# A change to a kernel

A Trainium2 kernel in raw Bass. Each change is traced through the code before it is run; then its result is given, and at the end why.

## The inputs

From the reference program:

~~~python
kernel_name = 'mk_gnn_preln_d2_gnn_r8_59b4fa'
~~~

The reference program's inputs, by name, type and shape:

~~~text
x: float32 [6250, 128]
src: int32 [106250]
dst: int32 [106250]
edge_type_16: int32 [106250]
L0_gnn_W1: float32 [128, 128]
L0_gnn_b1: float32 [128]
L0_gnn_W2: float32 [128, 128]
L0_gnn_b2: float32 [128]
L1_gnn_edge_emb_W: float32 [16, 32]
L1_gnn_msg_W: float32 [128, 160]
L1_gnn_msg_b: float32 [128]
L1_gnn_upd_W: float32 [128, 128]
L1_gnn_upd_b: float32 [128]
L1_gnn_ln_g: float32 [128]
L1_gnn_ln_b: float32 [128]
~~~

## The kernel

This version passes the check below. Parts that the changes do not touch are left out, as marked.

~~~python
import concourse.bass as bass
from concourse import mybir
from contextlib import ExitStack
from collections import namedtuple
P = 128
C = 8
GE = C * P
GROUPS_STEP = 4
STEPS_MAIN = 13
BLOCK_C = GROUPS_STEP * C
GROUPS = 2 * STEPS_MAIN * GROUPS_STEP
Early = namedtuple("Early", "start v blocks groups first")
def gnn_program(nc, N, x, src, dst, first_dst, etype_cols, etype, W1T, b1, W2T, b2, embT, msgWT, msg_b,
# ... lines 14 to 18 left out
    i32 = mybir.dt.int32
# ... lines 20 to 22 left out
    F = x.shape[1]
    TILES = x.shape[0] // P
    SPILL = 3
# ... lines 26 to 28 left out
    B = STEPS_MAIN
    NB = (B + 4, B + 4, B + 2)
    STORED = NB[2]
    OFF = (0, NB[0], NB[0] + NB[1])
    SORTED = max(NB)
    EXTRA = SORTED - B
    FIRST = tuple(n * GROUPS_STEP for n in NB)
    NG = tuple(GROUPS - f for f in FIRST)
    GOFF = (0, NG[0], NG[0] + NG[1])
    FIRST_GROUP = B * GROUPS_STEP
    BLOCK_COLS = SORTED * BLOCK_C
    WIN_G, WIN_B = P, 2 * P
    WINDOWS = TILES + 1
    COLS = WINDOWS * P + P
    UNITS = []
    while sum(map(len, UNITS)) < BUCKETS:
        at = sum(map(len, UNITS))
        UNITS.append(range(at, at + (7 if len(UNITS) < 4 else 6)))
    U, J = len(UNITS), 7
    assert sum(map(len, UNITS)) == BUCKETS and U % 2 == 0
    assert BLOCK_C == 32 and TILES == 49
    assert N + WIN_G <= COLS and N - 1 + WIN_B <= COLS
# ... lines 51 to 57 stand in the diff
    PAIRS_FROM = min(FIRST) * C
    NEAR_SLOTS, RING, WIDES = 3, 4, 3
    PAIR_UNITS = []
    while sum(map(len, PAIR_UNITS)) < BUCKETS:
        at = sum(map(len, PAIR_UNITS))
        PAIR_UNITS.append(range(at, at + (4 if len(PAIR_UNITS) < 4 else 3)))
    PAIR = 2 * U
    PAIRED = NB[1] // 2 * PAIR
# ... lines 66 to 69 left out
    with ctx:
        begins = {}
        def sb(name, shape, dt=fp32):
            begins[name] = -(-nc.sbuf_base // 32) * 32
            return ctx.enter_context(nc.sbuf_tensor(name, shape, dt))
        def placed(name, shape, dt, within, at):
            return nc.alloc_sbuf_tensor_at(name, shape, dt, offset=begins[within] + at)
        def sem(name):
            return ctx.enter_context(nc.semaphore(name))
# ... lines 79 to 92 left out
        base_all = sb("base_all", [P, GROUPS], i32)
        rel = sb("rel", [P, GROUPS * C])
        far = sb("far", [P, GROUPS * C])
        dst_all = sb("dst_all", [P, GROUPS * C], i32)
# ... lines 97 to 105 left out
        rel_last = sb("rel_last", [P, EXTRA * BLOCK_C])
# ... lines 107 to 114 left out
        columns_b = sb("columns_b", [P, P], bf16)
# ... lines 116 to 122 left out
        ones = sb("ones", [P, P])
        ones_b = sb("ones_b", [P, P], bf16)
        ident = sb("ident", [P, P])
# ... lines 126 to 129 left out
        wm = sb("wm", [P, F])
# ... lines 131 to 137 stand in the diff
        g_all = sb("g_all", [P, F])
# ... lines 139 to 143 left out
        hot = [sb(f"hot{s}", [P, C, P]) for s in range(2)]
        hot_b = [h[:, :, :].rearrange("p c f -> p (c f)").bitcast(bf16)[:, 0:GE].rearrange("p (c f) -> p c f", f=P)
                 for h in hot]
# ... lines 147 to 149 left out
        NEAR_IN = 4 * len(PAIR_UNITS[0]) * WIN_B
        type_f = placed("type_f", [P, K3, F], fp32, "src_in_all", NEAR_IN)
# ... lines 152 to 163 stand in the diff
        htab2 = placed("htab2", [P, TILES, 2, F], fp32r, "htab", 0)
        BEYOND = TILES * 8 * F - (begins["region_a"] - begins["htab"])
        stats = sb("stats", [P, TILES, 6])
        mean = sb("mean", [P, TILES])
        var = sb("var", [P, TILES])
# ... lines 169 to 175 stand in the diff
            n = 1
# ... lines 177 to 185 left out
            def take(shape, dt=fp32, size=4):
                a, at[0] = carve(region, at[0], shape, dt, size)
                return a
            return take
        take = carver(region_a)
# ... lines 191 to 193 left out
        BC = BLOCK_C
        code_i = take([P, 3 * BUCKETS], i32)
        code_f = take([P, 2, BUCKETS])
        code_T = take([BUCKETS, 2 * P], bf16, 2)
# ... lines 198 to 207 stand in the diff
        near_wide.append(placed(f"near_wide{WIDES - 1}", [P, 4, WIN_B], fp32r, "rows_all", 8 * GE))
        assert BEYOND + (RING - 1) * NEAR_IN <= 4 * 6300 and 8 * GE + 16 * WIN_B <= 4 * C * K3 * F
        assert begins["dst_all"] + 16 * (WIDES - 1) * WIN_B <= begins["first_tile"]
# ... lines 211 to 217 left out
        spilled = [placed("spilled0", [P, SPILL, 2, F], fp32r, "rel", 0),
                   placed("spilled1", [P, SPILL - 1, 2, F], fp32r, "rank1", 0),
# ... lines 220 to 225 stand in the diff
        assert 2 * WIDE + 3 * MESSAGES <= 4 * 6300 and 8 * GE + MESSAGES <= 4 * C * K3 * F
        assert WIDE <= 4 * (GROUPS * C) + 10 * BLOCK_COLS
        take = carver(region_a)
# ... lines 229 to 232 left out
        take = carver(region_a)
        h_t, r_t, o_t = ([take([P, wide, F]) for _ in range(4)] for _ in range(3))
        region_b = sb("region_b", [P, 6528])
        take = carver(region_b)
        BC, T = BLOCK_C, TILES
        TP = T + T % 2
        earlier = take([P, BC, TP], fp16, 2)
        same = take([P, BC, BC], fp16, 2)
        up_to = take([P, BC, BC], fp16, 2)
# ... lines 242 to 248 stand in the diff
        h_u = [take([P, n, F]) for _ in range(STEPS) for _, n in HALVES]
        take = carver(region_b)
# ... lines 251 to 257 left out
        take = carver(region_b)
# ... lines 259 to 263 left out
# ... lines 264 to 277 stand in the diff
        message_ps = [banks[:, 4 + 2 * s:6 + 2 * s, :].rearrange("p b (t f) -> p (b t) f", f=F) for s in range(2)]
        post_ps = [banks[:, 4 + k, :].rearrange("p (t f) -> p t f", f=F) for k in range(4)]
        turn_ps = [banks[:, k, :] for k in range(2)]
        y_ps = [banks[:, 2 + k, :].rearrange("p (t f) -> p t f", f=F) for k in range(2)]
        degree_ps = banks[:, 2, 128:128 + T]
# ... lines 283 to 293 left out
        weights_in = sem("weights_in")
        consts = sem("consts")
        cleared = sem("cleared")
        dve_step = sem("dve_step")
# ... lines 298 to 300 left out
# ... lines 301 to 307 stand in the diff
        types_done = sem("types_done")
        pre_ready = sems("pre_ready", 4)
# ... lines 310 to 317 stand in the diff
        unit_picked = sem("unit_picked")
        unit_summed = sem("unit_summed")
        slots_read = sem("slots_read")
# ... lines 321 to 323 left out
        near_stored = sems("near_stored", NEAR_SLOTS)
# ... lines 325 to 334 left out
# ... lines 335 to 342 stand in the diff
        code_T_done = sem("code_T_done")
        code_T_ready = sem("code_T_ready")
# ... lines 345 to 354 left out
        fb_added = sem("fb_added")
# ... lines 356 to 362 stand in the diff
# ... lines 363 to 374 left out
# ... lines 375 to 381 stand in the diff
# ... lines 382 to 387 left out
        h_ready = sems("h_ready", 2)
# ... lines 389 to 400 left out
# ... lines 401 to 408 stand in the diff
# ... lines 409 to 423 left out
            def done(self, ins):
                ins.then_inc(dve_step, 1)
                self.n += 1
            def wait(self):
                self.eng.wait_ge(dve_step, self.base + self.n)
# ... lines 429 to 438 left out
        def tiles_of(v):
            i, h = UNITS_POST[v]
            return range(i * STEP + HALVES[h][0], i * STEP + sum(HALVES[h]))
        def in_unit(v):
            return slice(tiles_of(v)[0], tiles_of(v)[-1] + 1)
        def nodes_of(t):
            return slice(t * P, (t + 1) * P)
# ... lines 446 to 454 left out
        class Group:
            def __init__(self, layer, k):
                self.k, self.n, self.g = k, GOFF[layer] + k, FIRST[layer] + k
                self.slot, self.ring = self.n % 2, self.n % 4
                self.done = self.n // 4 + 1
            def two_before(self):
                return (self.n - 2) % 4, (self.n - 2) // 4 + 1
# ... lines 462 to 545 left out
        def wide_piece(n, h):
            size, to = piece_tiles(n, h)[1], 1 if n >= PAIRED else 2
            return near_wide[(2 * n + h) % WIDES][:, 0:size * to, :].rearrange("p (j b) f -> p j b f", b=to)
        def near_stores(k):
            return 16 * len(range(k, NB[0] * U, NEAR_SLOTS))
        AGAIN = (0, 21, 12)
# ... lines 552 to 556 left out
        def _(sp):
# ... lines 558 to 560 left out
            sp.dma_start(far[:, 0:BLOCK_COLS].bitcast(i32), etype_cols[:, 0:BLOCK_COLS]).then_inc(edges_in, 16)
# ... lines 562 to 564 left out
            for to, w in ((w1, W1T), (w2, W2T), (wm, msgWT[0:F, :]), (wt, msgWT[F:F + ETD, :]), (wu, updWT)):
# ... lines 566 to 574 stand in the diff
            def store_codes(b, n):
                sp.wait_ge(code_T_ready, n)
# ... lines 577 to 657 left out
            for layer in range(LAYERS):
# ... lines 659 to 685 left out
                if layer == 1:
                    sp.wait_ge(code_T_stored, 32 * STORED)
                    sp.wait_ge(edges_in, EDGE_LOADS + 32)
                    sp.wait_ge(near_widened, 2 * NB[1] * U)
                    for u in range(2):
# ... lines 691 to 698 stand in the diff
# ... lines 699 to 763 left out
        def _(pool):
# ... lines 765 to 774 left out
            nc.gpsimd.memset(ones_b[:, :], 1.0).then_inc(consts, 1)
            nc.gpsimd.memset(eps[:, :], EPS).then_inc(consts, 1)
# ... lines 777 to 802 stand in the diff
                        pool.wait_ge(y_stored[k], 16 * len(range(k, NV, 2)))
                    return
                for h in range(2):
                    pool.wait_ge(stored[h], 16 * STEPS * (layer + 1))
# ... lines 807 to 830 left out
            for layer in range(LAYERS):
                to = rows_f if layer else rows
                for k in range(NG[layer]):
# ... lines 834 to 839 left out
                    if this.n >= 2:
                        ring, done = this.two_before()
                        pool.wait_ge(summed[ring], done)
                    gather(layer, to[this.slot], src_all[:, this.g * C:(this.g + 1) * C], gathered[this.ring])
                    if layer == 2:
# ... lines 845 to 854 stand in the diff
# ... lines 855 to 870 left out
        def _(act):
# ... lines 872 to 882 left out
            def first_parts(i, h, layer, what, value):
                what.then_inc(h_ready[h], 1)
                act.wait_ge(h_ready[h], i * 2 + (layer * 2 * STEPS + 1))
                nc.scalar.activation(htab[:, tiles(i, h), part(0)], value[h], ACT.Copy).then_inc(h_ready[h], 1)
            x_tiles = lambda j, t: xres[:, t, :]
            def make_rows():
                act.wait_ge(code_T_stored, 32 * STORED)
                for k in range(NEAR_SLOTS):
# ... lines 891 to 901 stand in the diff
                        nc.scalar.activation(htab2[:, in_unit(v - 1), 0, :], h_u[v - 1],
                                             ACT.Copy).then_inc(first_part, 1)
# ... lines 904 to 1112 left out
        def _(pe):
            def mm(to, left, right, start=True, stop=True):
                return nc.tensor.matmul(to, left, right, start=start, stop=stop)
            def window_sum(layer, s):
# ... lines 1117 to 1123 left out
                                  (c, k) == (0, 0), (c, k) == (C - 1, K3 - 1))
# ... lines 1125 to 1135 stand in the diff
                return last
# ... lines 1137 to 1146 left out
            def sort_turn(n):
                pe.wait_ge(consts, CONSTS)
                pe.wait_ge(code_f_ready, n)
# ... lines 1150 to 1168 stand in the diff
                u, slot = n % U, n % 3
# ... lines 1170 to 1247 left out
            for layer in range(LAYERS):
# ... lines 1249 to 1306 left out
                def step(b, first):
# ... lines 1308 to 1312 left out
                    for u in range(U):
# ... lines 1314 to 1325 left out
                        if layer == 2:
                            picked_unit(c, u, b * U + u)
# ... lines 1328 to 1350 stand in the diff
                            pe.wait_ge(msgs_ready[k % 4], k // 4 + 1)
# ... lines 1352 to 1360 stand in the diff
                                pe.wait_ge(block_added, OFF[2] + EARLY[2][i].blocks)
                            for j, t in enumerate(half_tiles(i, half)):
                                last = mm(spare_ps[j], agg[:, nodes_of(t)], wu[:, :])
                        last.then_inc(summed[this.ring], 1)
# ... lines 1365 to 1370 stand in the diff
# ... lines 1371 to 1420 left out
                if layer == 1:
                    for i in range(NE[1], NV):
                        unit_products(1, i, post_ps[i - NE[1]]).then_inc(products_done, 1)
                    for s in range(NE[1], NV + 1):
# ... lines 1425 to 1430 left out
                        if s > NE[1]:
                            i = s - 1
                            pe.wait_ge(turn_read, i + 1)
# ... lines 1434 to 1453 stand in the diff
            V = nc.vector
            def chained(*instructions):
                for make in instructions:
                    steps.done(make())
                    steps.wait()
# ... lines 1459 to 1546 left out
            def of_pairs(to, numbers, pairs, op):
                n, size = to.shape[1], to.shape[2]
                return V.tensor_tensor(twos(to), twos(numbers), pairs.unsqueeze(2).broadcast_to([P, n, size // 2, 2]), op)
# ... lines 1550 to 1568 left out
            def sort_ranks(b):
                for to, from_, at, n in ((earlier, earlier, 26, 24), (earlier, same, 0, 16), (earlier, earlier, 14, 12)):
                    steps.wait()
# ... lines 1572 to 1597 stand in the diff
                pair = lambda a: a.unsqueeze(2).broadcast_to([P, BC, 2])
# ... lines 1599 to 1707 left out
# ... lines 1708 to 1714 stand in the diff
# ... lines 1715 to 1971 left out
# ... lines 1972 to 1978 stand in the diff
                        dve.wait_ge(group_added, groups)
                    if blocks:
                        dve.wait_ge(block_added, blocks)
# ... lines 1982 to 1998 stand in the diff
# ... lines 1999 to 2002 left out
# ... lines 2003 to 2019 stand in the diff
# ... lines 2020 to 2045 left out
                    def group_hot(k):
# ... lines 2047 to 2052 left out
                        if layer == 2 and k > 0:
                            before = Group(layer, k - 1)
                            dve.wait_ge(hot_ready[before.ring], before.done)
                        made = of_pairs((hot_b[this.slot], hot[this.slot], hot_narrow)[layer][:, :, :], every(columns_b, C),
                                        rel_pairs[:, at:at + C, :], ALU.is_equal)
                        if layer == 2:
# ... lines 2059 to 2069 stand in the diff
                        dve.wait_ge(types_done, k + 1)
                        V.tensor_tensor(rows_f[this.slot], type_ps, rows_f[this.slot], ALU.add).then_inc(pre_ready[k % 4], 1)
                    def sort_step(u):
                        if u == 0:
                            if b == 0:
                                sort_own()
# ... lines 2076 to 2082 stand in the diff
                            if b < STORED:
                                sort_turned(b, b + 1, 32 * b if b else None)
                            if b + 2 < SORTED:
# ... lines 2086 to 2099 stand in the diff
                                sort_same(b + 2, 0)
                        elif u == 6 and b + 2 < SORTED:
                            sort_same(b + 2, 1)
                            sort_own()
                        elif u == 7 and b + 2 < SORTED:
                            sort_ranks(b + 2)
                        if b == NB[0] - 1 and u >= 3:
                            far_edges(u - 3)
                    def copy_spills(pair):
                        if pair == 0:
# ... lines 2110 to 2125 left out
                    for u in range(U):
# ... lines 2127 to 2159 left out
                        elif layer == 0 and u == add_at and not first:
# ... lines 2161 to 2168 stand in the diff
                            if at in (16, 17):
# ... lines 2170 to 2181 left out
                if layer == 0:
# ... lines 2183 to 2196 stand in the diff
                        dve.wait_ge(fallback_prepared, 2)
                    def fb_group(g, first):
                        V.tensor_copy(fb_idx_cols[:, :], src_all[:, bass.ds(g * C, C)]).then_inc(fb_idx, 1)
# ... lines 2200 to 2209 left out
                        def fb_window(w, first):
# ... lines 2211 to 2218 left out
                            V.tensor_single_scalar(far_w[:, :], far_w[:, :], float(-P), op=ALU.add).then_inc(fb_added, 1)
                            dve.wait_ge(fb_summed, at)
# ... lines 2221 to 2227 stand in the diff
                    loop(dve, GROUPS, fb_group)
                    dve.wait_ge(fb_added, (layer + 1) * ADDS * GROUPS)
# ... lines 2230 to 2232 left out
                    elif layer == 2:
                        last_again()
# ... lines 2235 to 2254 stand in the diff
                        if s < NV:
# ... lines 2256 to 2288 left out
    N, F = a["x"].shape
# ... lines 2290 to 2299 left out
    blocks = GROUPS // 2
# ... lines 2301 to 2321 left out
~~~

## The check

Each version is built for the chip and then run in the instruction-level simulator with its race detector on. The run must end, and the outputs must be finite and agree with the reference within bounds. A version can fail by a data race, a semaphore race, a deadlock, NaN or inf, wrong values, a read of memory that it has not written, or a refusal by the build. The simulator fills memory that was never written with NaN and refuses most reads of bytes that still belong to an earlier tile.

## Change 1, to the kernel above

~~~diff
--- before.py
+++ after.py
@@ -51,7 +51,13 @@
     HALVES = ((0, 4), (4, 3))
     STEP = 7
     DIGIT = 16
-    assert WIN_B == DIGIT * DIGIT
+    HIGHS = WIN_B // DIGIT + 2
+    COUNTS = [[]] + [[range(b * GROUPS_STEP, (b + 1) * GROUPS_STEP)] for b in range(NB[0] - 1)]
+    COUNTS[-1].append(range(FIRST[0] - GROUPS_STEP, FIRST[0]))
+    for g in range(FIRST[0], GROUPS):
+        COUNTS[1 + (g - FIRST[0]) // 3].append(range(g, g + 1))
+    COUNTS_BEFORE = [sum(map(len, COUNTS[:b])) for b in range(NB[0] + 1)]
+    assert max(map(len, COUNTS)) <= GROUPS_STEP and COLS % DIGIT == 0 and N // DIGIT + HIGHS <= COLS // DIGIT
     STEPS = TILES // STEP
     EPS = 1e-5
     K3 = 3
@@ -131,7 +137,7 @@
         wt = sb("wt", [ETD, F])
         wu = sb("wu", [P, F])
         emb = sb("emb", [ETD, P // TYPES, TYPES])
-        b1_row = sb("b1_row", [P, F])
+        b1_all = sb("b1_all", [P, F])
         b2_all = sb("b2_all", [P, F])
         msg_all = sb("msg_all", [P, F])
         upd_all = sb("upd_all", [P, F])
@@ -152,12 +158,9 @@
         type_p = placed("type_p", [P, K3, F], bf16, "src_in_all", NEAR_IN + 4 * K3 * F)
         assert NEAR_IN + 6 * K3 * F <= 8 * J * P
         hot_end = hot[0][:, C // 2:C, :].rearrange("p c f -> p (c f)").bitcast(bf16)
-        halves_of_hot = hot[1][:, C // 2:C, :].rearrange("p c f -> p (c f)").bitcast(bf16)
-        hot_half = [halves_of_hot[:, s * GE // 2:(s + 1) * GE // 2].rearrange("p (c f) -> p c f", f=P) for s in range(2)]
         from_hot = [h[:, :].rearrange("p (j f) -> p j f", f=P) for h in (*src_hot, hot_end[:, 0:J * P])]
         agg = sb("agg", [P, COLS])
         x_or_cnt = sb("x_or_cnt", [P, COLS])
-        cnt = x_or_cnt[:, :]
         xres = x_or_cnt[:, 0:TILES * F].rearrange("p (t f) -> p t f", f=F)
         htab = sb("htab", [P, TILES, K3 * F], bf16)
         region_a = sb("region_a", [P, 6300])
@@ -169,7 +172,7 @@
         std = sb("std", [P, TILES])
         rinv = sb("rinv", [P, TILES])
         has = sb("has", [P, TILES])
-        count_rows = sb("count_rows", [TILES, P])
+        deg = sb("deg", [P, WINDOWS])
         rstd = [sb(f"rstd{k}", [P, TILES]) for k in range(3)]
         nmr = [sb(f"nmr{k}", [P, TILES]) for k in range(3)]
         def carve(region, at, shape, dt, size):
@@ -198,10 +201,7 @@
         sort_small = take([P, 4, BC])
         split_codes = [take([P, 2 * BC, 2], fp16, 2) for _ in range(2)]
         slot_pairs = take([P, BC, 2], fp16, 2)
-        rel_i = take([P, 3, BC], i32)
-        digit_pairs = take([P, 2 * BC, 2], bf16, 2)
-        digit_hot = take([P, 2 * BC, DIGIT], bf16, 2)
-        spread = take([DIGIT, DIGIT, DIGIT])
+        take_low = placed("take_low", [DIGIT, DIGIT // 2, P], fp32, "region_a", (4 * 6300 - 4 * DIGIT // 2 * P) // 32 * 32)
         near_in = [placed(f"near_in{k}", [P, NEAR_IN // 2], bf16, "region_a", BEYOND + k * NEAR_IN) for k in range(RING - 1)]
         near_in.append(placed(f"near_in{RING - 1}", [P, NEAR_IN // 2], bf16, "src_in_all", 0))
         near_wide = [placed(f"near_wide{k}", [P, 4, WIN_B], fp32r, "dst_all", 16 * k * WIN_B) for k in range(WIDES - 1)]
@@ -220,6 +220,13 @@
                    placed("spilled2", [P, 1, 2, F], fp32r, "rel_last", 0)]
         assert begins["far_block"] == begins["rel_last"] + 4 * EXTRA * BLOCK_C
         assert 8 * SPILL * F <= 4 * GROUPS * C and 8 * (SPILL - 1) * F <= 4 * BLOCK_COLS and 8 * F <= 8 * EXTRA * BLOCK_C
+        count2 = placed("count2", [DIGIT, COLS // DIGIT], fp32, "x_or_cnt", 0)
+        digits = placed("digits", [P, GROUPS, 2, C, 2], bf16, "x_or_cnt", 2048)
+        dst_high = placed("dst_high", [P, GROUPS, C], i32, "x_or_cnt", 2048 + 64 * GROUPS)
+        dst_low = placed("dst_low", [P, GROUPS, C], i32, "x_or_cnt", 2048 + 96 * GROUPS)
+        base_high = placed("base_high", [P, GROUPS], i32, "x_or_cnt", 2048 + 128 * GROUPS)
+        block_high = placed("block_high", [P, GROUPS], i32, "x_or_cnt", 2048 + 132 * GROUPS)
+        digit_hot = placed("digit_hot", [P, 2 * GROUPS_STEP * 2 * C, HIGHS], bf16, "x_or_cnt", 2048 + 136 * GROUPS)
         types_wide = placed("types_wide", [GROUPS, GE], i32, "x_or_cnt", 0)
         types_row = placed("types_row", [GROUPS, GE], bf16, "rank1", 0)
         assert 2 * GE <= 4 * BLOCK_COLS
@@ -242,7 +249,6 @@
         before_row = take([P, TP], fp16, 2)
         tile_by_col = take([P, BC, TP], fp16, 2)
         tile_row = take([P, TP], fp16, 2)
-        digit_mask = take([DIGIT, DIGIT, DIGIT], bf16, 2)
         coded = take([P, BC, 2 * BUCKETS], fp16, 2)
         slot_hot = take([P, BC, P], fp16, 2)
         take = carver(region_b)
@@ -264,14 +270,14 @@
         all_w = limits[:, 0, 0:C]
         banks = ctx.enter_context(nc.psum_tensor("banks", [P, 8, 512], fp32))
         sum_ps = [banks[:, 0, 2 * s * P:(2 * s + 1) * P] for s in range(2)]
-        cnt_ps = [banks[:, 0, (2 * s + 1) * P:(2 * s + 2) * P] for s in range(2)]
+        count_ps = banks[:, 0, P:P + 1]
         bsum_ps = [[banks[:, k, 0:WIN_B] for k in own] for own in ((1, 3), (1, 4), (1, 1))]
         pair_ps = [banks[:, k, 0:2 * WIN_B].rearrange("p (b f) -> p b f", f=WIN_B) for k in (1, 4)]
         spill_ps = [banks[:, k, 0:2 * WIN_B].rearrange("p (b f) -> p b f", f=WIN_B) for k in (5, 6)]
-        bcnt_ps = banks[:, 2, 0:WIN_B]
         code_T_ps = banks[0:BUCKETS, 2, 256:512]
-        digits_ps = banks[0:DIGIT, 2, 0:DIGIT]
-        before_ps = banks[:, 2, 64:64 + TP]
+        digits_ps = [banks[0:DIGIT, 2, k * HIGHS:(k + 1) * HIGHS] for k in range(GROUPS_STEP)]
+        before_ps = banks[:, 2, 76:76 + TP]
+        assert GROUPS_STEP * HIGHS <= 76 and 76 + TP <= 128
         table_ps = banks[:, 2, 128:128 + 2 * BUCKETS]
         near_ps = [banks[:, 4 + 2 * h:6 + 2 * h, :].rearrange("p b (t f) -> p (b t) f", f=WIN_B) for h in range(2)]
         type_ps = banks[:, 2:4, :].rearrange("p b (c f) -> p (b c) f", f=F)
@@ -301,7 +307,6 @@
         type_rows_ready = sem("type_rows_ready")
         gathered = sems("gathered", 4)
         hot_ready = sems("hot_ready", 4)
-        hot_halved = sem("hot_halved")
         summed = sems("summed", 4)
         types_loaded = sems("types_loaded", 4)
         types_hot_ready = sems("types_hot_ready", 4)
@@ -310,8 +315,6 @@
         msgs_ready = sems("msgs_ready", 4)
         group_added = sem("group_added")
         block_added = sem("block_added")
-        group_counted = sem("group_counted")
-        block_counted_in = sem("block_counted_in")
         src_loaded = sems("src_loaded", 2)
         src_hot_ready = sem("src_hot_ready")
         dst_hot_ready = sem("dst_hot_ready")
@@ -335,8 +338,9 @@
         fallback_prepared = sem("fallback_prepared")
         digit_hot_ready = sem("digit_hot_ready")
         digits_done = sem("digits_done")
-        spread_ready = sem("spread_ready")
-        block_counted = sem("block_counted")
+        digits_ready = sem("digits_ready")
+        counted = sem("counted")
+        rows_biased = sem("rows_biased")
         coded_ready = sem("coded_ready")
         table_done = sem("table_done")
         code_f_ready = sem("code_f_ready")
@@ -356,7 +360,6 @@
         sums_cleared = sem("sums_cleared")
         sums_ready = sem("sums_ready")
         degree_done = sem("degree_done")
-        rinv_ready = sem("rinv_ready")
         products_done = sem("products_done")
         rows_scaled = sem("rows_scaled")
         stats_known = sem("stats_known")
@@ -375,7 +378,6 @@
         first_part = sem("first_part")
         rest_made = sem("rest_made")
         second_part = sem("second_part")
-        count_rows_in = sem("count_rows_in")
         h2_made = sem("h2_made")
         h2_stored = sems("h2_stored", 2)
         h2_loaded = sems("h2_loaded", 3)
@@ -401,8 +403,7 @@
         UNITS_POST = [(i, h) for i in range(STEPS) for h in range(2)]
         NV = len(UNITS_POST)
         CONSTS = 14
-        CLEARED = 5
-        SOON = STEP
+        CLEARED = 4
         SOONER = 4
         ROW_PARTS = (slice(0, SOONER * STEP), slice(SOONER * STEP, TILES))
         MARGIN = 40
@@ -566,9 +567,7 @@
                 sp.dma_start(to[:, :], w).then_inc(weights_in, 16)
             for k in range(P // TYPES):
                 sp.dma_start(emb[:, k, :], embT).then_inc(weights_in, 16)
-            sp.wait_ge(cleared, 4)
-            sp.dma_start(b1_row[0:1, :], b1.partition_broadcast(1)).then_inc(weights_in, 16)
-            for to, b in ((b2_all, b2), (msg_all, msg_b), (upd_all, upd_b)):
+            for to, b in ((b1_all, b1), (b2_all, b2), (msg_all, msg_b), (upd_all, upd_b)):
                 sp.dma_start(to[:, :], b.partition_broadcast(P)).then_inc(weights_in, 16)
             sp.dma_start(g_all[:, :], ln_g.partition_broadcast(P)).then_inc(weights_in, 16)
             sp.dma_start(b_all[:, :], ln_b.partition_broadcast(P)).then_inc(weights_in, 16)
@@ -691,8 +690,6 @@
                         load_unit(0, u)
                 if layer == 0:
                     sp.wait_ge(sums_ready, 1)
-                    sp.dma_start(count_rows[:, :], cnt[0:1, 0:TILES * P].rearrange("a (t p) -> a t p", p=P))\
-                        .then_inc(count_rows_in, 16)
                     for k in range(NEAR_SLOTS):
                         sp.wait_ge(near_stored[k], near_stores(k))
                     for n in range(RING):
@@ -777,26 +774,34 @@
             nc.gpsimd.memset(ones[:, :], 1.0).then_inc(consts, 1)
             nc.gpsimd.memset(below[:, :], 1.0).then_inc(cleared, 1)
             nc.gpsimd.memset(ident[:, :], 0.0).then_inc(cleared, 1)
-            nc.gpsimd.memset(b1_row[:, :], 0.0).then_inc(cleared, 1)
-            nc.gpsimd.memset(digit_mask[:, :, :], 0.0).then_inc(cleared, 1)
+            nc.gpsimd.memset(take_low[:, :, :], 0.0).then_inc(cleared, 1)
             nc.gpsimd.memset(up_to, 1.0).then_inc(cleared, 1)
             pool.wait_ge(cleared, CLEARED)
             nc.gpsimd.affine_select(out=up_to, in_=up_to, compare_op=ALU.is_ge, fill=0.0,
                                     base=0, pattern=[[1, BC], [-1, BC]], channel_multiplier=0).then_inc(consts, 1)
-            nc.gpsimd.affine_select(out=digit_mask[:, :, :], in_=digit_mask[:, :, :], compare_op=ALU.not_equal, fill=1.0,
-                                    base=0, pattern=[[-1, DIGIT], [0, DIGIT]], channel_multiplier=1).then_inc(consts, 1)
+            nc.gpsimd.affine_select(out=take_low[:, :, :], in_=take_low[:, :, :], compare_op=ALU.not_equal, fill=1.0,
+                                    base=0, pattern=[[-DIGIT, DIGIT // 2], [1, P]], channel_multiplier=-1).then_inc(consts, 1)
             nc.gpsimd.affine_select(out=ident[:, :], in_=ident[:, :], compare_op=ALU.not_equal, fill=1.0,
                                     base=0, pattern=[[-1, P]], channel_multiplier=1).then_inc(consts, 1)
             nc.gpsimd.affine_select(out=below[:, :], in_=below[:, :], compare_op=ALU.is_gt, fill=0.0,
                                     base=0, pattern=[[1, P]], channel_multiplier=-1).then_inc(consts, 1)
+            def row_rest(v):
+                pool.wait_ge(first_part, v + 1)
+                nc.gpsimd.tensor_tensor(htab2[:, in_unit(v), 1, :], h_u[v], htab2[:, in_unit(v), 0, :].bitcast(fp32), ALU.subtract)\
+                    .then_inc(rest_made, 1)
             def clear_sums(layer):
                 for i, v in enumerate(ORDER[1] if layer == 1 else range(NV)):
                     own = tiles_of(v)
                     if layer == 1:
                         pool.wait_ge(sums_ready, 2)
+                    if layer == 0 and i >= 3:
+                        row_rest(i - 3)
                     pool.wait_ge(products_done, layer * NV + i + 1)
                     nc.gpsimd.memset(agg[:, own[0] * P:(own[-1] + 1) * P], 0.0).then_inc(sums_cleared, 1)
                 nc.gpsimd.memset(agg[:, TILES * P:], 0.0).then_inc(sums_cleared, 1)
+                if layer == 0:
+                    for v in range(NV - 3, NV):
+                        row_rest(v)
             def table_complete(layer):
                 if layer == 2:
                     for k in range(2):
@@ -845,10 +850,6 @@
                         for i in range(NE[2]):
                             if ADD_AT[i] == k:
                                 last_sum(i)
-                    if this.n == 1:
-                        for h in range(2):
-                            pool.wait_ge(h_ready[h], 2 * STEPS)
-                        nc.gpsimd.memset(cnt, 0.0).then_inc(sums_cleared, 1)
                 if layer == 0:
                     pool.wait_ge(far_known, 1)
                     far_n = pool.value_load(flag[0:1, 0:1], min_val=0, max_val=P)
@@ -891,11 +892,9 @@
                     act.wait_ge(near_stored[k], near_stores(k))
                 for v in range(NV + 1):
                     if v < NV:
-                        act.wait_ge(rinv_ready, 1 if v < 2 else 2)
-                        act.wait_ge(products_done, v + 1)
+                        act.wait_ge(rows_biased, v + 1)
                         for j, t in enumerate(tiles_of(v)):
-                            last = nc.scalar.activation(h_u[v][:, j, :], post_ps[v % 4][:, j, :], ACT.Relu,
-                                                        scale=rinv[:, t:t + 1])
+                            last = nc.scalar.activation(h_u[v][:, j, :], h_u[v][:, j, :], ACT.Relu, scale=has[:, t:t + 1])
                         last.then_inc(rows_scaled, 1)
                     if v > 0:
                         act.wait_ge(rows_scaled, v)
@@ -1125,11 +1124,7 @@
                 return last
             def window_count(s):
                 for c in range(C):
-                    mm(cnt_ps[0], ones_b[:, :], hot_b[s][:, c, :], c == 0, c == C - 1)
-            def half_count(s):
-                for c in range(C // 2):
-                    last = mm(cnt_ps[0], ones_b[:, :], hot_half[s][:, c, :], c == 0, c == C // 2 - 1)
-                return last
+                    mm(count_ps, hot_b[s][:, c, :], ones_b[:, 0:1], c == 0, c == C - 1)
             def type_rows_of_group(s):
                 for c in range(C):
                     last = mm(type_ps[:, c, :], types_hot[s][:, c * P:(c + 1) * P], type_rows[:, :])
@@ -1150,19 +1145,18 @@
                 for k in range(2):
                     last = nc.tensor.transpose(code_T_ps[:, k * P:(k + 1) * P], code_f[:, k, :], ident[:, :])
                 last.then_inc(code_T_done, 1)
-            def block_digits(b):
-                pe.wait_ge(digit_hot_ready, b + 1)
-                if b > 0:
-                    pe.wait_ge(block_counted_in, b)
+            def count_digits(b):
+                pe.wait_ge(digit_hot_ready, b)
+                pe.wait_ge(counted, COUNTS_BEFORE[b])
                 pe.wait_ge(code_T_ready, min(b + 1, STORED))
-                for c in range(BLOCK_C):
-                    last = mm(digits_ps, digit_hot[:, c, :], digit_hot[:, BLOCK_C + c, :], c == 0, c == BLOCK_C - 1)
+                at = 0
+                for k, groups in enumerate(COUNTS[b]):
+                    for g in groups:
+                        for c in range(C):
+                            last = mm(digits_ps[k], digit_hot[:, at + c, 0:DIGIT], digit_hot[:, at + C + c, :],
+                                      (g, c) == (groups[0], 0), (g, c) == (groups[-1], C - 1))
+                        at += 2 * C
                 last.then_inc(digits_done, 1)
-            def block_count(b):
-                pe.wait_ge(spread_ready, b + 1)
-                if b + 1 < SORTED:
-                    pe.wait_ge(slots_read, b + 2)
-                mm(bcnt_ps, ones[0:DIGIT, :], spread.rearrange("p a b -> p (a b)")).then_inc(block_counted, 1)
             def row_tile(first, t):
                 return t if t < TILES else bass.ds(first + (t - TILES), 1)
             def near_build(n, h):
@@ -1328,23 +1322,20 @@
                             if b * U + u > 0:
                                 summed_unit(b * U + u - 1)
                         if layer == 0 and u == 3:
-                            block_digits(b)
+                            if b > 0:
+                                count_digits(b)
                             if b + 2 < SORTED:
                                 sort_before(b + 3)
                             if b + 1 < SORTED:
                                 sort_table(b + 2)
-                        if layer == 0 and u == 7:
-                            block_count(b)
-                            if b + 1 < STORED:
-                                sort_turn(b + 2)
+                        if layer == 0 and u == 7 and b + 1 < STORED:
+                            sort_turn(b + 2)
                         if k is None:
                             continue
                         this = Group(layer, k)
                         pe.wait_ge(hot_ready[this.ring], this.done)
                         if this.n > 0:
                             pe.wait_ge(group_added, this.n)
-                            if layer == 0:
-                                pe.wait_ge(group_counted, this.n)
                             if layer == 2 and halves_before(k) > 0:
                                 pe.wait_ge(z2_made, halves_before(k))
                         if layer == 2:
@@ -1352,9 +1343,6 @@
                         else:
                             pe.wait_ge(gathered[this.ring], 16 * C * this.done)
                         last = window_sum(layer, this.slot)
-                        if layer == 0:
-                            pe.wait_ge(hot_halved, this.n + 1)
-                            last = half_count(this.slot)
                         if layer == 2 and unit_at(k) is not None:
                             i, half = unit_at(k)
                             if EARLY[2][i].blocks:
@@ -1365,6 +1353,12 @@
                     before = c.first_tile if layer != 1 else None
                     if layer == 0 and b == NB[0] - 1:
                         near_unit(NB[0] * U, before, before)
+                        pe.wait_ge(counted, COUNTS_BEFORE[NB[0]])
+                        for k in range(DIGIT // 2):
+                            last = mm(degree_ps, take_low[:, k, :],
+                                      count2[:, 0:TILES * P // DIGIT].rearrange("p (t k) -> p t k", k=DIGIT // 2)[:, :, k],
+                                      k == 0, k == DIGIT // 2 - 1)
+                        last.then_inc(degree_done, 1)
                         pe.wait_ge(far_ready, 1)
                         mm(flag_ps, far_one[:, 0:1], ones[:, 0:1]).then_inc(setup_done, 1)
                 if layer == 2:
@@ -1434,20 +1428,12 @@
                             pe.wait_ge(y_read, i - 1)
                             unit_y(i, y_ps[(i - NE[1]) % 2], turned[i % 2]).then_inc(y_made, 1)
                     continue
-                for t in range(SOON):
-                    last = mm(degree_ps[:, t:t + 1], cnt[:, nodes_of(t)], ident[:, 0:1])
-                last.then_inc(degree_done, 1)
                 for v in range(NV):
                     if v >= 4:
-                        pe.wait_ge(rows_scaled, v - 3)
+                        pe.wait_ge(rows_biased, v - 3)
                     for j, t in enumerate(tiles_of(v)):
-                        mm(post_ps[v % 4][:, j, :], agg[:, nodes_of(t)], weight[:, :], True, False)
-                        last = mm(post_ps[v % 4][:, j, :], cnt[:, nodes_of(t)], b1_row[:, :], False, True)
+                        last = mm(post_ps[v % 4][:, j, :], agg[:, nodes_of(t)], weight[:, :])
                     last.then_inc(products_done, 1)
-                    if v == 1:
-                        pe.wait_ge(count_rows_in, 16)
-                        pe.wait_ge(rinv_ready, 1)
-                        mm(degree_ps[:, SOON:], count_rows[:, :], ident[0:TILES, SOON:TILES]).then_inc(degree_done, 1)
         @block.vector
         def _(dve):
             steps = Steps(dve)
@@ -1572,26 +1558,46 @@
                     steps.done(V.tensor_tensor(to[:, :, 0:n], to[:, :, 0:n], from_[:, :, at:at + n], ALU.add))
                 steps.wait()
                 chained(lambda: V.tensor_reduce(out=rank1[:, b * BC:(b + 1) * BC], in_=earlier[:, :, 0:14], axis=AX.X, op=ALU.add))
-            def digits_of(b):
-                here = rel_last[:, (b - B) * BC:(b - B + 1) * BC] if b >= B else rel[:, b * BC:(b + 1) * BC]
-                chained(lambda: V.tensor_copy(rel_i[:, 0, :], here))
-                steps.done(V.tensor_single_scalar(rel_i[:, 1, :], rel_i[:, 0, :], 4, op=ALU.arith_shift_right))
-                steps.done(V.tensor_single_scalar(rel_i[:, 2, :], rel_i[:, 0, :], DIGIT - 1, op=ALU.bitwise_and))
+            def make_digits(k):
+                if k == 0:
+                    for h in range(2):
+                        dve.wait_ge(h_ready[h], 2 * STEPS)
+                    steps.done(V.memset(count2[:, :], 0.0))
+                    chained(lambda: V.tensor_single_scalar(base_high[:, :], base_all[:, :], 4, op=ALU.arith_shift_right))
+                    chained(lambda: V.tensor_copy(block_high[:, :], base_high[:, :]))
+                    last = slice(FIRST_GROUP, NB[0] * GROUPS_STEP)
+                    by_step = lambda a: a[:, last].rearrange("p (n g) -> p n g", g=GROUPS_STEP)
+                    steps.done(V.tensor_copy(by_step(block_high), by_step(base_high)[:, :, 0:1]
+                                             .broadcast_to([P, NB[0] - B, GROUPS_STEP])))
+                    steps.done(V.tensor_single_scalar(dst_high.rearrange("p g c -> p (g c)"), dst_all[:, :], 4,
+                                                      op=ALU.arith_shift_right))
+                    steps.done(V.tensor_single_scalar(dst_low.rearrange("p g c -> p (g c)"), dst_all[:, :], DIGIT - 1,
+                                                      op=ALU.bitwise_and))
+                    return
                 steps.wait()
-                steps.done(V.tensor_copy(digit_pairs, rel_i[:, 1:3, :].rearrange("p k c -> p (k c)").unsqueeze(2)
-                                         .broadcast_to([P, 2 * BC, 2])))
+                size = [P, GROUPS, C, 2]
+                V.tensor_copy(digits[:, :, 0, :, :], dst_low[:, :, :].unsqueeze(3).broadcast_to(size))
+                V.tensor_tensor(digits[:, :, 1, :, :], dst_high[:, :, :].unsqueeze(3).broadcast_to(size),
+                                block_high[:, :].unsqueeze(2).unsqueeze(3).broadcast_to(size), ALU.subtract).then_inc(digits_ready, 1)
             def make_digit_hot(b):
-                if b > 0:
-                    dve.wait_ge(digits_done, b)
-                steps.wait()
-                of_pairs(digit_hot, columns_b[:, 0:DIGIT].unsqueeze(1).broadcast_to([P, 2 * BC, DIGIT]), digit_pairs,
-                         ALU.is_equal).then_inc(digit_hot_ready, 1)
-            def make_spread(b):
-                dve.wait_ge(digits_done, b + 1)
-                if b > 0:
-                    dve.wait_ge(block_counted, b)
-                V.tensor_tensor(spread, digits_ps.unsqueeze(1).broadcast_to([DIGIT, DIGIT, DIGIT]), digit_mask[:, :, :], ALU.mult)\
-                    .then_inc(spread_ready, 1)
+                dve.wait_ge(digits_ready, 1)
+                if b > 1:
+                    dve.wait_ge(digits_done, b - 1)
+                at = 0
+                for groups in (COUNTS[b][0:1] + [range(COUNTS[b][1][0], COUNTS[b][-1][-1] + 1)] if len(COUNTS[b]) > 1 else COUNTS[b]):
+                    n = len(groups) * 2 * C
+                    pairs = digits[:, groups[0]:groups[-1] + 1, :, :, :].rearrange("p g d c two -> p (g d c) two")
+                    last = of_pairs(digit_hot[:, at:at + n, :], columns_b[:, 0:HIGHS].unsqueeze(1).broadcast_to([P, n, HIGHS]), pairs,
+                                    ALU.is_equal)
+                    at += n
+                last.then_inc(digit_hot_ready, 1)
+            def add_counts(b):
+                dve.wait_ge(digits_done, b)
+                for k, groups in enumerate(COUNTS[b]):
+                    at = dve.value_load(base_high[0:1, groups[0]:groups[0] + 1], min_val=0, max_val=N // DIGIT)
+                    if COUNTS_BEFORE[b] + k > 0:
+                        dve.wait_ge(counted, COUNTS_BEFORE[b] + k)
+                    V.tensor_tensor(count2[:, bass.ds(at, HIGHS)], count2[:, bass.ds(at, HIGHS)], digits_ps[k], ALU.add)                        .then_inc(counted, 1)
             def sort_codes(b, k, own=None):
                 rank = rank1[:, bass.ds(b * BC, BC)]
                 near, spill = (sort_small[:, i, :] for i in (0, 2))
@@ -1708,7 +1714,6 @@
             sort_codes(0, 1, own)
             sort_hot()
             sort_tiles(1)
-            digits_of(0)
             sort_first(2)
             sort_slots(0, 1)
             make_hots(0)
@@ -1972,7 +1977,7 @@
             now = (NB[0] - B) * BC
             far_n = None
             for layer in range(LAYERS):
-                def window_add(at, size, ps, cps, groups, blocks, added, counted, spill=None):
+                def window_add(at, size, ps, groups, blocks, added, spill=None):
                     base = dve.value_load(base_all[0:1, bass.ds(at, 1)], min_val=0, max_val=N)
                     window = bass.ds(base, size)
                     if groups:
@@ -1982,17 +1987,11 @@
                     if spill is not None:
                         chained(lambda: V.tensor_tensor(agg[:, window], agg[:, window], spill, ALU.add))
                     V.tensor_tensor(agg[:, window], agg[:, window], ps, ALU.add).then_inc(added, 1)
-                    if layer == 0:
-                        if groups:
-                            dve.wait_ge(group_counted, groups)
-                        if blocks:
-                            dve.wait_ge(block_counted_in, blocks)
-                        V.tensor_tensor(cnt[:, window], cnt[:, window], cps, ALU.add).then_inc(counted, 1)
                 def group_add(k, blocks):
                     this = Group(layer, k)
                     dve.wait_ge(summed[this.ring], this.done)
                     slot = this.slot if layer else 0
-                    window_add(this.g, WIN_G, sum_ps[slot], cnt_ps[slot], this.n, blocks, group_added, group_counted)
+                    window_add(this.g, WIN_G, sum_ps[slot], this.n, blocks, group_added)
                     if layer == 2 and unit_at(k) is not None:
                         i, half = unit_at(k)
                         if half == 0:
@@ -2003,17 +2002,13 @@
                 def block_add(b, groups):
                     blocks = OFF[layer] + b
                     dve.wait_ge(unit_summed, (OFF[1] + added_with(b) if layer == 1 else blocks + 1) * U)
-                    if layer == 0:
-                        dve.wait_ge(block_counted, blocks + 1)
-                        if b + 1 < STORED:
-                            dve.wait_ge(code_T_done, b + 2)
                     ps = pair_ps[b // 2 % 2][:, b % 2, :] if layer == 1 else bsum_ps[layer][b % 2]
                     spill = spill_ps[b // 2 % 2][:, b % 2, :] if layer == 1 and b * U < PAIRED else None
-                    window_add(b * GROUPS_STEP, WIN_B, ps, bcnt_ps, groups, blocks, block_added, block_counted_in, spill)
+                    window_add(b * GROUPS_STEP, WIN_B, ps, groups, blocks, block_added, spill)
                 def groups_before(at):
                     return GOFF[layer] + sum(place <= at - behind for place in PLACES[layer])
                 behind = 2 if layer == 0 else 1
-                cleared_at = 2 if layer == 0 else 2 + layer * (2 * STEPS + 1)
+                cleared_at = 1 + layer * (2 * STEPS + 1)
                 def main(b, first):
                     c = Count(dve, layer, b, first)
                     def source_hot(n):
@@ -2059,11 +2054,6 @@
                             made.then_inc(hot_narrow_ready, 1)
                         else:
                             made.then_inc(hot_ready[this.ring], 1)
-                    def halve_hot(k):
-                        this = Group(layer, k)
-                        dve.wait_ge(hot_ready[this.ring], this.done)
-                        V.tensor_tensor(hot_half[this.slot], hot_b[this.slot][:, 0:C // 2, :], hot_b[this.slot][:, C // 2:C, :],
-                                        ALU.add).then_inc(hot_halved, 1)
                     def group_rows(k):
                         this = Group(layer, k)
                         dve.wait_ge(gathered[this.ring], 16 * C * this.done)
@@ -2076,7 +2066,8 @@
                                 sort_ranks(1)
                             if b + 1 < SORTED:
                                 owns.append(sort_codes(b + 1, 0))
-                            make_digit_hot(b)
+                            if b > 0:
+                                make_digit_hot(b)
                         elif u == 1:
                             if b + 1 < SORTED:
                                 sort_codes(b + 1, 1, owns[-1])
@@ -2086,14 +2077,16 @@
                                 sort_tiles(b + 2)
                         elif u == 2 and b + 1 < SORTED:
                             sort_hot()
-                        elif u == 3 and b + 1 < NB[0]:
-                            digits_of(b + 1)
+                        elif u == 3 and b == 0:
+                            make_digits(0)
+                            make_digits(1)
                         elif u == 5:
                             if b + 1 < SORTED:
                                 dve.wait_ge(table_done, b + 2)
                             if b + 2 < SORTED:
                                 sort_first(b + 3)
-                            make_spread(b)
+                            if b > 0:
+                                add_counts(b)
                             if b + 1 < SORTED:
                                 sort_slots(b + 1, b + 2)
                             if b + 2 < SORTED:
@@ -2161,8 +2154,6 @@
                             block_add(b - 1, groups_before(at))
                         if layer == 0:
                             sort_step(u)
-                            if hot_next is not None:
-                                halve_hot(hot_next)
                         if layer == 1:
                             if at % PAIR == min(11, (LAST[1] - 1 - at // PAIR * PAIR) // 2):
                                 copy_spills(at // PAIR)
@@ -2183,14 +2174,16 @@
                     dve.wait_ge(setup_done, 1)
                     V.tensor_copy(flag[0:1, 0:1], flag_ps).then_inc(far_known, 1)
                 dve.wait_ge(block_added, OFF[layer] + NB[layer])
-                dve.wait_ge(block_counted_in, NB[0])
                 if layer == 0:
+                    dve.wait_ge(degree_done, 1)
+                    steps.done(V.tensor_copy(deg[:, 0:TILES], degree_ps))
+                    steps.wait()
                     dve.wait_ge(far_known, 1)
                     far_n = dve.value_load(flag[0:1, 0:1], min_val=0, max_val=P)
                 with dve.If(far_n > 0):
                     ADDS = 3 * WINDOWS + 1
                     if layer == 0:
-                        V.memset(cnt, 0.0).then_inc(fallback_prepared, 1)
+                        V.memset(deg[:, :], 0.0).then_inc(fallback_prepared, 1)
                         dve.wait_ge(fallback_prepared, 1)
                     if layer == 2:
                         V.tensor_copy(far[:, STORED * BC:SORTED * BC], far_group[:, (STORED - B) * BC:]).then_inc(fallback_prepared, 1)
@@ -2221,7 +2214,7 @@
                             window = bass.ds(w * P, P)
                             V.tensor_tensor(agg[:, window], agg[:, window], sum_ps[0], ALU.add).then_inc(fb_added, 1)
                             if layer == 0:
-                                V.tensor_tensor(cnt[:, window], cnt[:, window], cnt_ps[0], ALU.add).then_inc(fb_added, 1)
+                                V.tensor_tensor(deg[:, bass.ds(w, 1)], deg[:, bass.ds(w, 1)], count_ps, ALU.add).then_inc(fb_added, 1)
                             else:
                                 dve.engine_nop().then_inc(fb_added, 1)
                         loop(dve, WINDOWS, fb_window)
@@ -2235,20 +2228,16 @@
                         dve.wait_ge(again_stored, 48 * NE[1] + 16 * NE[2])
                 dve.engine_nop().then_inc(sums_ready, 1)
                 if layer == 0:
-                    for k, own in enumerate((slice(0, SOON), slice(SOON, TILES))):
-                        dve.wait_ge(degree_done, k + 1)
-                        steps.done(V.tensor_single_scalar(has[:, own], degree_ps[:, own], 1.0, op=ALU.min))
-                        chained(lambda: V.tensor_single_scalar(rinv[:, own], degree_ps[:, own], 1.0, op=ALU.max))
-                        V.reciprocal(rinv[:, own], rinv[:, own]).then_inc(rinv_ready, 1)
-                def unit_rest(v):
-                    dve.wait_ge(first_part, v + 1)
-                    V.tensor_tensor(htab2[:, in_unit(v), 1, :], h_u[v],
-                                    htab2[:, in_unit(v), 0, :].bitcast(fp32), ALU.subtract).then_inc(rest_made, 1)
+                    steps.done(V.tensor_single_scalar(has[:, :], deg[:, 0:TILES], 1.0, op=ALU.min))
+                    chained(lambda: V.tensor_single_scalar(rinv[:, :], deg[:, 0:TILES], 1.0, op=ALU.max))
+                    chained(lambda: V.reciprocal(rinv[:, :], rinv[:, :]))
                 if layer == 0:
-                    for k in range(NEAR_SLOTS):
-                        dve.wait_ge(near_stored[k], near_stores(k))
                     for v in range(NV):
-                        unit_rest(v)
+                        dve.wait_ge(products_done, v + 1)
+                        for j, t in enumerate(tiles_of(v)):
+                            last = V.scalar_tensor_tensor(out=h_u[v][:, j, :], in0=post_ps[v % 4][:, j, :], scalar=rinv[:, t:t + 1],
+                                                          in1=b1_all[:, :], op0=ALU.mult, op1=ALU.add)
+                        last.then_inc(rows_biased, 1)
                     continue
                 if layer == 1:
                     for s in range(NE[1], NV + 1):
~~~

### Trace

1. The hunks in order.
 - Constants HIGHS = 18, COUNTS, COUNTS_BEFORE.
 - `b1_row` becomes `b1_all`; `hot_half`, `cnt` and `count_rows` go; `deg` [P, 50] comes.
 - `take_low` goes at the end of `region_a`; `rel_i`, `digit_pairs`, the old `digit_hot` and `spread` go.
 - `count2`, `digits`, `dst_high`, `dst_low`, `base_high`, `block_high` and `digit_hot` go into `x_or_cnt`; `digit_mask` goes.
 - PSUM: `count_ps` in bank 0, four `digits_ps` in bank 2, `before_ps` moved, `bcnt_ps` gone.
 - Semaphores: `hot_halved`, `group_counted`, `block_counted_in`, `spread_ready`, `block_counted`, `rinv_ready`, `count_rows_in` replaced by `digits_ready`, `counted`, `rows_biased`. CLEARED becomes 4.
 - SP: bias loads lose the `cleared` wait; the count-row load goes. Pool: `take_low` constant, `row_rest`, no `cnt` memset.
 - ACT: Relu in place with scale `has`. PE: `count_digits`, degree matmuls, products without bias. DVE: digits, counts, bias step.

2. COUNTS by hand. NB[0] = 17, FIRST[0] = 68, GROUPS = 104. COUNTS[1..16] first hold blocks 0..15; COUNTS[16] also gets groups 64..67. Groups 68..103 go three each into COUNTS[1..12]. The longest list is 4. Columns: 64 + 3·16 = 112 for b = 1..12, 64 for 13..15, 128 for 16; `digit_hot` has 128. The merged second range in `make_digit_hot` is consecutive, so its `at` matches that of `count_digits`.

3. Space. `x_or_cnt` is COLS·4 = 6528·4 = 26112 B. `count2` takes 408·4 = 1632 ≤ 2048. `digits` is 64·104 B, the others 32, 32, 4 and 4 times 104, so `digit_hot` starts at 16192 and ends at 20800. SBUF itself loses 512 B and gains 200.

4. Does `take_low` collide in `region_a`? It spans 21088 to 25184. BEYOND = 50176 − 37632 = 12544, so `near_in[2]` is 20736..24832 and overlaps. Those loads stand in SP's sequence behind `sp.wait_ge(sums_ready, 1)`, and DVE raises that after `dve.wait_ge(degree_done, 1)`, hence after PE's read. The sort carve's lower part is partly left out; the removed takes freed 384 + 256 + 2048 + 1024 = 3712 B, and the printed ones are small. Its exact top cannot be formed.

5. Is x still being read when `count2` and the digits overwrite it? `make_digits(0)` waits `h_ready[h]` ≥ 14, the threshold formerly used before the whole-array clear. Each `first_parts` call gives two increments, seven times per half. Whether ACT reaches 14 without DVE work beyond b = 0, u = 3 lies in left-out lines; that is a residual deadlock question without printed support.

6. Digit semaphores. b = 0: no count. b = 1: DVE u = 0 makes the hots, `digit_hot_ready` = 1; PE u = 3 waits 1 and `counted` ≥ 0, `digits_done` = 1; DVE u = 5 waits 1 and adds four. b = 2: `make_digit_hot` waits `digits_done` ≥ 1; PE waits `counted` ≥ 4. b = 16: PE waits `digits_done`'s predecessor adds through COUNTS_BEFORE[16] = 51, then two more adds reach 53 = COUNTS_BEFORE[17], which the degree step waits for. All counts are met.

7. Bank 2 conflicts. `digits_ps` ends at 72, `before_ps` lies in 76..126. After PE writes digits it runs `sort_before` and `sort_table`; at u = 5 DVE first waits `table_done` ≥ b + 2, so those writes are over before `add_counts`. The next PE write is `sort_turn(b + 2)`, which waits `code_f_ready`. That signal's number matches `sort_slots(b + 1, b + 2)`, issued after `add_counts`; the Trainium skill's PSUM page calls the VectorE queue strict FIFO. Its increment is not printed.

8. For b = 0 the removed `block_digits(0)` also took away `code_T_ready` ≥ 1 before `sort_before(3)`. DVE reads `code_T_ps` in `sort_turned(0, 1)` at u = 1, and `sort_tiles(2)`, whose number fits `sort_before(3)`, comes after it. PE needs those tiles, so the order stands if its left-out wait is on them.

9. Does another accumulation break? Each `digits_ps[k]` closes before the next begins, on one queue. The Trainium skill's PSUM page says a `first_mm` clears bits, not data, so finished sums survive.

10. Count values. Low and high digits are 0..15 and dst_high − block_high. A bf16 difference outside 0..17 matches nothing. Offset at most 255 with base low digit 15 gives 270 // 16 = 16, inside 18. An edge beyond the window but inside 18 digits belongs to the far case, where `deg` is cleared and recounted. Groups 52..67 take their step's first base; main groups take `base_all` unchanged, whose construction is left out.

11. Degree matmul: `take_low[l, k, p]` is 1 where p = 16k + l; `count2` column 8t + k is high digit of node tile t. The sum over k gives degree [128, 49]. Fp32, 16 partitions at 0: legal. Memset of `count2` precedes every add through `steps.wait`.

12. Bias algebra: relu((s·rinv + b1)·has) equals the old relu((s + cnt·b1)/max(cnt, 1)) for cnt = 0 and cnt > 0. `scalar_tensor_tensor` has one PSUM input, as the rule requires. `b1_all` comes by DMA; DVE reads it after `products_done`, and PE formerly read `b1_row` itself, so its `weights_in` wait covers that load (the line is left out).

13. DVE now writes `h_u` in `region_b` without the `near_stored` wait that ACT keeps. Are near staging buffers there? With BUCKETS = 52 the sort takes already fill about 25544 of 26112 B in layer 0, so staging that runs beside the sort cannot be in `region_b`. No overlap.

14. Pool's `row_rest` writes `htab2` after `first_part`, raised by ACT after its near and code waits. Deadlock? Products wait only `rows_biased`, v = 4 on 1, v = 13 on 10; DVE waits only products. Neither waits on Pool.

15. Constants: before Pool's own wait `cleared` is raised by below, ident, take_low, up_to = 4. The affine select replaces one for one, so 14 holds. `cleared_at` is 1 + 15·layer with one memset fewer. In layer 0 `summed` now follows `window_sum` alone; PE waits `group_added` before reusing bank 0.

16. Forecast: no printed line gives a fault. The riskiest new access is `add_counts` reading bank 2 beside PE, closed by `table_done` before it and `code_f_ready` after it. The doubts left are the early `h_ready` wait and the unseen carve top. A pass is expected.

Verdict before the run: it passes the check (chance of passing: 75 in 100).

### Result

The version passed the check. It also gave the right result on a Trainium2 chip.

## Why change 1 passed

A near version failed with a data race:

~~~text
RaceCondition: Single-core race (core 0)
READ(base_high_76) without proper synchronization with prior op WRITE(base_high_76) which is DVE instruction #164, but this READ is only synchronized with DVE instructions through #152.
Prior Instruction I-26270 : DVE TensorScalarPtr out=[dt.int32@base_high_76_set:[[104, 128], [1, 104]]] in=[dt.int32@base_all_set:[[104, 128], [1, 104]], 4] op0=AluOpType.arith_shift_right reverse0=False op1=AluOpType.bypass reverse1=False apply_transpose=False is_tensor_scalar_addr=False is_scalar_tensor_tensor=False is_tensor_tensor_scan=False negate_second_output=False  update:S[dve_step]++1
[cut]
~~~

From that version to this one (the hunks that bear on the fault; 11 others are left out):

~~~diff
--- before.py
+++ after.py
@@ -1563,5 +1564,5 @@
                         dve.wait_ge(h_ready[h], 2 * STEPS)
                     steps.done(V.memset(count2[:, :], 0.0))
-                    steps.done(V.tensor_single_scalar(base_high[:, :], base_all[:, :], 4, op=ALU.arith_shift_right))
+                    chained(lambda: V.tensor_single_scalar(base_high[:, :], base_all[:, :], 4, op=ALU.arith_shift_right))
                     chained(lambda: V.tensor_copy(block_high[:, :], base_high[:, :]))
                     last = slice(FIRST_GROUP, NB[0] * GROUPS_STEP)
~~~

The break point is the start of `make_digits(0)`. `base_high` is written by a shift, and the next Vector instruction, `V.tensor_copy(block_high[:, :], base_high[:, :])`, reads it. `chained` runs `steps.done(make())` and only then `steps.wait()`, so it protects what follows it, not its own instruction. The version shown wraps the shift itself: `chained(lambda: V.tensor_single_scalar(base_high[:, :], base_all[:, :], 4, op=ALU.arith_shift_right))`. The queue therefore waits for the shift's `dve_step` increment before the copy.

The near version used `steps.done(...)` for the shift, and the copy followed with no wait between. Its message names the write as DVE #164, an `arith_shift_right` of `base_all` by 4 that updates `dve_step`, and says the read is synchronized only through #152. The message as printed does not name the reader; it is likely that copy. The rule comes from the message and from the Trainium skill's VectorE page: consecutive DVE instructions do not make a same-engine read-after-write safe without a semaphore.

The later links are kept too. The copy is `chained` before the `by_step` write to `block_high`, `make_digits(1)` opens with `steps.wait()`, and `make_digit_hot` waits `digits_ready`. The 11 other hunks between the versions are not printed. The version shown passed the check and was right on a chip.

The trace in hindsight. No step decided it: step 11 cites `steps.wait` for the `count2` memset, but none follows `base_high` into `block_high`, so the near fault's place went unchecked. Step 7 is false in "The next PE write is `sort_turn(b + 2)`": the guard is `b + 1 < STORED`, STORED is 15, so this holds only to b = 13. For 14 and 15 the next `count_digits` waits on `digit_hot_ready` and `counted`; after 16 the degree matmuls wait for 53. Its `table_done` wait is likewise skipped at b = 16, where no sort matmul is issued, and at b = 15 only `sort_table` follows the digits. Step 16 repeats the `table_done` and `code_f_ready` claim without these limits. Steps 4, 5, 7, 8, 12 and 13 rested partly on left-out lines; the pass settles their doubts for the check, including the early `h_ready` wait and the carve top. The numbers of steps 2, 3, 4 and 6 recount correctly.

To carry over. When a change adds a chain of Vector instructions, check for each read of a just-written buffer that a wait stands between writer and reader; a helper that waits after its own instruction does not cover what that instruction reads.
